# A change to a kernel

A Trainium2 kernel in raw Bass. Each change is traced through the code before it is run; then its result is given, and at the end why.

## The inputs

From the reference program:

~~~python
kernel_name = 'mk_recurrent_d1_jaxref_r4_5720d6'
~~~

The reference program's inputs, by name, type and shape:

~~~text
L0_attn_x: float32 [2, 2048, 256]
L0_attn_Ws: float32 [16, 256]
L0_attn_bs: float32 [16]
L0_attn_Wi: float32 [16, 256]
L0_attn_bi: float32 [16]
L0_attn_Wo: float32 [256, 16]
L0_attn_bo: float32 [256]
L0_attn_Wg: float32 [256, 256]
L0_attn_bg: float32 [256]
L0_attn_ln_w: float32 [256]
L0_attn_ln_b: float32 [256]
L0_attn_A: float32 [16, 16]
L0_ffn_input_ids: int32 [2, 128]
L0_ffn_gate_w: float32 [16, 256]
L0_ffn_gate_b: float32 [16]
L0_ffn_w13: float32 [16, 256, 256]
L0_ffn_w2: float32 [16, 256, 128]
L0_ffn_w13_s: float32 [256, 256]
L0_ffn_w2_s: float32 [256, 128]
~~~

## The kernel

This version passes the check below. Parts that the changes do not touch are left out, as marked.

~~~python
import concourse.bass as bass
from concourse import mybir
from contextlib import ExitStack
import numpy as np
SEG_TILES = (8, 16, 8)
TOKENS_PER_TILE, EXPERTS, CHOICES = 128, 16, 4
SEG_BLOCKS = tuple((n * TOKENS_PER_TILE * CHOICES + EXPERTS * (TOKENS_PER_TILE - 1)) // TOKENS_PER_TILE for n in SEG_TILES)
SEG_REGION = (0, 1, 0)
REGION_BLOCKS = (max(SEG_BLOCKS[0], SEG_BLOCKS[2]), SEG_BLOCKS[1])
def recurrent_gated_moe(nc: bass.Bass, x, w13t, w2t, router_wt, router_b, gate_wt, gate_b_row, state_wt, input_wt,
                        state_b, input_b, rec_at, out_wt, out_b_row, ln_w, ln_b, out, x_slots, y_slots):
    f32, f16, bf16, i32, u32 = (mybir.dt.float32, mybir.dt.float16, mybir.dt.bfloat16, mybir.dt.int32,
                                mybir.dt.uint32)
    ALU, ACT, AX = mybir.AluOpType, mybir.ActivationFunctionType, mybir.AxisListType
    P = 128
    T, D = x.shape
    KD = D // P
    NT = T // P
    E = router_wt.shape[2]
    N = rec_at.shape[0]
    F = w2t.shape[0]
# ... lines 22 to 35 left out
    NSEG = len(SEG_TILES)
# ... lines 37 to 39 left out
    PAIRS = [(s, b, min(2, SEG_BLOCKS[s] - b)) for s in range(NSEG) for b in range(0, SEG_BLOCKS[s], 2)]
    NPAIR = len(PAIRS)
    PAIR_END = [sum(p[0] <= s for p in PAIRS) for s in range(NSEG)]
    SEG_GROUPS = [range(TILE0[s] // GT, (TILE0[s] + SEG_TILES[s]) // GT) for s in range(NSEG)]
    seg_of_group = {g: s for s in range(NSEG) for g in SEG_GROUPS[s]}
    WG, W2 = KD * 2 * F, D
    WH = WG + W2
    WE = 2 * WH
    STAGES = 4
    SPLIT3 = ((0, 0), (0, 1), (1, 0))
    SLOTS = 3
    ORDER_E = (E, *range(E))
    MID = P - N
# ... lines 53 to 57 left out
    XB_RING, YS_RING, AHEAD = 6, 5, 5
# ... lines 59 to 62 left out
    with ctx:
        def sb(name, shape, dt=f32):
            return ctx.enter_context(nc.sbuf_tensor(name, shape, dt))
        def sem(name):
            return ctx.enter_context(nc.semaphore(name))
        w_all = sb("w_all", [P, E, WE], f16)
        w_shared = sb("w_shared", [P, WE], f16)
        mix_sb = sb("mix_sb", [P, NT, D])
        sh_hT = sb("sh_hT", [P, 2, T], f16)
        xn_parts = sb("xn_parts", [P, XN_RING, BT, 2, D], f16)
# ... lines 73 to 80 left out
        outw_p = x_flat[:, 0:G * D].bitcast(f16).rearrange("p (i g d) -> p i g d", i=2, g=G)
        r_at = G * D
        u_sb = x_flat[:, r_at:r_at + BW].rearrange("p (c j) -> p c j", j=L)
        H = [x_flat[:, r_at + (1 + i) * BW:r_at + (2 + i) * BW].rearrange("p (c j) -> p c j", j=L) for i in range(2)]
        H_p = x_flat[:, r_at + 3 * BW:r_at + 4 * BW].bitcast(f16).rearrange("p (i c j) -> p i c j", i=2, j=L)
        PW = 2 * 2 * D
        xn_f = sb("xn_f", [P, 2, BT, D])
        xn_flat = xn_f[:, :, :, :].rearrange("p r b d -> p (r b d)")
        xg_T = xn_flat[:, 0:PW].bitcast(f16).rearrange("p (s w) -> p s w", s=2)
        silu_sb = xn_flat[:, PW:PW + 4 * F].rearrange("p (s b f) -> p s b f", s=2, b=2)
        h_sb = xn_flat[:, PW + 4 * F:PW + 8 * F].rearrange("p (s b f) -> p s b f", s=2, b=2)
        y_ring = sb("y_ring", [P, YS_RING, 2, D])
        xT_at = [mix_sb[:, (b + 1) * BT:(b + 2) * BT, :].rearrange("p n d -> p (n d)") for b in range(NB - 1)]
        xT_at.append(y_ring[:, :, :, :].rearrange("p r b d -> p (r b d)")[:, 0:BT * D])
        xT = [v.bitcast(f16).rearrange("p (i k t) -> p i k t", i=2, k=KD) for v in xT_at]
        w_stage = sb("w_stage", [P, STAGES, WH])
        st_flat = w_stage[:, :, :].rearrange("p s w -> p (s w)")
        x_blk = st_flat[:, 0:XB_RING * PW // 2].bitcast(f16).rearrange("p (r b w) -> p r b w", r=XB_RING, b=2)
# ... lines 99 to 105 stand in the diff
            at[0] += width
            assert at[0] <= 6 * D
            v = v if dt is f32 else v.bitcast(dt)
            return v.rearrange(pattern, **dims) if pattern else v
        gate_f = scratch_of(KD * D, "p (k d) -> p k d", k=KD)
        state_f = scratch_of(2 * KD * N, "p (i k n) -> p i k n", i=2, k=KD)
        state_rep = scratch_of(KD * G * N, "p (k g n) -> p k g n", k=KD, g=G)
        state_sum = scratch_of(KD * N, "p (k n) -> p k n", k=KD)
        state_w = scratch_of(KD * N, "p (k n) -> p k n", k=KD)
        lnb_rep = scratch_of(KD * P, "p (k m) -> p k m", k=KD)
        gate_b = scratch_of(D)
        stats = sb("stats", [P, NT, 6])
        mean_var = sb("mean_var", [P, NT, 2])
        var2 = sb("var2", [P, 2, NT])
        rstd2 = sb("rstd2", [P, 2, NT])
        newton = sb("newton", [P, 2, NT])
# ... lines 122 to 124 left out
        ident_f, ident_h = sb("ident_f", [P, P]), sb("ident_h", [P, P], f16)
        shift_f = sb("shift_f", [P, P])
        before_h, ones_h = sb("before_h", [P, P], f16), sb("ones_h", [P, P], f16)
        tri_h = sb("tri_h", [E, 2, E], f16)
        pick_f = sb("pick_f", [NT, BT, P])
        ones_col, ones_row3 = sb("ones_col", [P, 1]), sb("ones_row3", [3, P], bf16)
        zero_h = sb("zero_h", [P, 2 * D], f16)
        lnw_sb, lnb_sb = sb("lnw_sb", [P, KD]), sb("lnb_sb", [P, KD])
        router_f, router_p = sb("router_f", [P, KD, E]), sb("router_p", [P, 2, KD, E], f16)
        router_bias = sb("router_bias", [P, E])
        gate_p = sb("gate_p", [P, 2, KD, D], f16)
        gate_bias = sb("gate_bias", [P, D])
        state_pad = sb("state_pad", [P, 2, KD, 2 * P - N], f16)
# ... lines 138 to 142 left out
        outw_f, outw_c = sb("outw_f", [P, D]), sb("outw_c", [P, 2, D], f16)
# ... lines 144 to 148 left out
        idx_h = sb("idx_h", [P, GT, TOPK], f16)
        iota_e, iota_blk = sb("iota_e", [P, E], f16), sb("iota_blk", [E, max(SEG_BLOCKS)])
        chosen = sb("chosen", [P, NT, TOPK, E], f16)
        chosen_2 = sb("chosen_2", [P, GT, 2, E], f16)
        chosen_any = sb("chosen_any", [P, NT, E], f16)
        count_i = sb("count_i", [E, 2], i32)
        nblk_f, nblk_h = sb("nblk_f", [E, 1]), sb("nblk_h", [E, P], f16)
        blk_start, blk_end = sb("blk_start", [P, E]), sb("blk_end", [E, 1])
        ended = sb("ended", [E, max(SEG_BLOCKS)])
        slot_e = sb("slot_e", [P, GT, E])
        picked = sb("picked", [P, GT, TOPK, E])
        q_sb = picked[:, :, :, :].rearrange("p n k e -> p (n k e)").rearrange("p (n d) -> p n d", n=FT)
        slot_f = sb("slot_f", [P, GT * TOPK])
        slot_u = sb("slot_u", [P, NT * TOPK], u32)
        expert_of = sb("expert_of", [1, NBLK + VL], i32)
        topk_w, norm = sb("topk_w", [P, NT, TOPK]), sb("norm", [P, NT])
        bank = [ctx.enter_context(nc.psum_tensor(f"bank{i}", [P, 512], f32)) for i in range(8)]
# ... lines 166 to 172 stand in the diff
        xs_view = [v.rearrange("(b p) w -> p b w", p=P) for v in x_slots]
        ys_view = [v.rearrange("(b p) d -> p b d", p=P) for v in y_slots]
        scores_flat = scores[:, :, :].rearrange("p n e -> p (n e)")
        Hv = [H_p[:, i, :, :].rearrange("p c j -> p (c j)") for i in range(2)]
        def rank_cols(g):
            return RANK[:, g % RANK_SETS * GT * E:(g % RANK_SETS + 1) * GT * E]
        x_in = [sem(f"x_in{i}") for i in range(X_RING)]
        router_in, rb_in, lnw_in, lnb_in = sem("router_in"), sem("rb_in"), sem("lnw_in"), sem("lnb_in")
        sb_in, ib_in, rec_in = sem("sb_in"), sem("ib_in"), sem("rec_in")
        gate_in, state_in, input_in = sem("gate_in"), sem("state_in"), sem("input_in")
        gb_in, ob_in, br_in = sem("gb_in"), sem("ob_in"), sem("bias_rows_in")
        outw_in, outw_placed = sem("outw_in"), sem("outw_placed")
        w_in = [sem(f"w_in{i}") for i in range(STAGES)]
        filled = [sem(f"filled{i}") for i in range(2)]
        x_slotted = [sem(f"x_slotted{s}") for s in range(NSEG)]
        xb_in = [sem(f"x_block_in{i}") for i in range(XB_RING)]
        y_out = [sem(f"y_out{i}") for i in range(YS_RING)]
        y_in = [sem(f"y_in{i}") for i in range(FIN_RING)]
        xf_in = [sem(f"x_fin_in{i}") for i in range(FIN_RING)]
        stored = sem("stored")
        zeroed, diagonal, shifted = sem("zeroed"), sem("diagonal"), sem("shifted")
        ones_set, before_set, tri_set, iota_set, pick_set = (sem("ones_set"), sem("before_set"), sem("tri_set"),
                                                             sem("iota_set"), sem("pick_set"))
        router_split, bn_done, bn_agg, scale_step, ratio_step = (sem("router_split"), sem("bn_done"), sem("bn_agg"),
                                                                 sem("scale_step"), sem("ratio_step"))
        x_lo, xT_lo, choose_step, any_done, blocks_step, slots_step = (
            sem("x_lo"), sem("xT_lo"), sem("choose_step"), sem("any_done"), sem("blocks_step"), sem("slots_step"))
        w_lo, sh_hidden, sh_lo, gate_pre = sem("w_lo"), sem("sh_hidden"), sem("sh_lo"), sem("gate_pre")
        gate_w_step, gate_b_step, state_step, state_b_step = (sem("gate_w_step"), sem("gate_b_step"), sem("state_step"),
                                                              sem("state_b_step"))
# ... lines 203 to 221 stand in the diff
            eng.wait_ge(s, 1)
            eng.sem_inc(s, -1)
        def differs(eng):
            eng.wait_ge(flag_step, 3)
            return eng.value_load(flag[0:1, 0:1], min_val=0, max_val=P * C)
        U_SLOT = 4
        SCAN0 = [U_SLOT + 4, U_SLOT + 4 + 25]
        CHECK, FALLBACK, PARTS = U_SLOT + 55, U_SLOT + 59, U_SLOT + 60
        UNIT_PAIR = (40, 44, 48, 52, 70, 74, 78, 82, 86)
        UNIT_SLOT = {SLOTS * p: c for c, p in enumerate(UNIT_PAIR)}
        def scan_place(slot):
            for p in range(2):
                at_ = slot - SCAN0[p]
                if 0 <= at_ < 24 and at_ % 3 < 2:
                    return p, at_ // 3 * 2 + at_ % 3
# ... lines 237 to 239 left out
        def y_landed(n):
            return 16 * (n // YS_RING + 1)
        block = ctx.enter_context(nc.Block())
        @block.sync
        def _(eng):
# ... lines 245 to 248 left out
            def load_weights(n):
# ... lines 250 to 253 left out
                eng.dma_start(w_stage[:, i, WG:WH], w2t[:, e_idx, :]).then_inc(w_in[i], 16)
# ... lines 255 to 271 left out
            def load_blocks(n):
                s, b, nb = PAIRS[n]
                if n == 0:
                    eng.wait_ge(w_lo, E + 1)
                if n >= XB_RING:
                    eng.wait_ge(pair_t, n - XB_RING + 1)
                eng.wait_ge(x_slotted[s], 16 * TOPK * SEG_TILES[s])
                eng.dma_start(x_blk[:, n % XB_RING, 0:nb, :], xs_view[SEG_REGION[s]][:, b:b + nb, :])\
                    .then_inc(xb_in[n % XB_RING], 16)
            def store_y(n):
                s, b, nb = PAIRS[n]
                eng.wait_ge(pair_y, n + 1)
                eng.dma_start(ys_view[s][:, b:b + nb, :], y_ring[:, n % YS_RING, 0:nb, :]).then_inc(y_out[n % YS_RING], 16)
# ... lines 285 to 295 left out
            def beside(slot):
                if slot == U_SLOT:
                    eng.wait_ge(x_normed, NB)
                    eng.wait_ge(outw_step, 3)
                    for g in range(G):
                        eng.dma_start(outw_p[g * N:(g + 1) * N, :, g, :],
                                      outw_c[g * N:(g + 1) * N, :, :]).then_inc(outw_placed, 16)
                if (c := unit_place(slot, -6)) is not None:
                    load_x_again(c)
                if (c := unit_place(slot, 14)) is not None:
                    store_out(c)
            for n in range(AHEAD):
                load_blocks(n)
            for n in range(NPAIR + 1):
                if n + AHEAD < NPAIR:
                    load_blocks(n + AHEAD)
                beside(SLOTS * n)
                beside(SLOTS * n + 1)
                if n >= 2:
                    store_y(n - 2)
                beside(SLOTS * n + 2)
            store_y(NPAIR - 1)
# ... lines 318 to 323 left out
        def _(eng):
            for t in (zero_h[:, :], ident_h[:, :], ident_f[:, :], shift_f[:, :], rec_bd[:, :], state_pad[:, :, :, :],
# ... lines 326 to 333 left out
            for j, (t, base) in enumerate(((ident_h, 0), (ident_f, 0), (shift_f, N))):
# ... lines 335 to 341 left out
            for j, cmp in enumerate((ALU.is_ge, ALU.is_gt)):
# ... lines 343 to 351 left out
            def slot_x(s):
                if s < 2:
                    eng.wait_ge(filled[s], 16)
                else:
                    eng.wait_ge(pair_t, PAIR_END[0])
                for n in range(TILE0[s], TILE0[s] + SEG_TILES[s]):
# ... lines 358 to 360 left out
                    for k in range(TOPK):
                        eng.indirect_dma_start(
                            out=x_slots[SEG_REGION[s]],
                            out_offset=bass.IndirectOffsetOnAxis(ap=slot_u[:, n * TOPK + k:n * TOPK + k + 1], axis=0),
                            in_=xn_parts[:, b % XN_RING, n % BT, :, :].rearrange("p i d -> p (i d)"),
                            in_offset=None).then_inc(x_slotted[s], 16)
            def gather_y(c):
                r, s = c % FIN_RING, max(s for s in range(NSEG) if TILE0[s] <= c * FT)
                if c * FT == TILE0[s]:
                    for n in range(PAIR_END[s] - YS_RING, PAIR_END[s]):
                        eng.wait_ge(y_out[n % YS_RING], y_landed(n))
# ... lines 372 to 375 left out
                for k in range(TOPK):
                    for j in range(FT):
                        n = c * FT + j
                        eng.indirect_dma_start(
                            out=fin_y[:, r, j, k, :], out_offset=None, in_=y_slots[s],
                            in_offset=bass.IndirectOffsetOnAxis(ap=slot_u[:, n * TOPK + k:n * TOPK + k + 1], axis=0))\
# ... lines 382 to 387 left out
        def _(eng):
            def transposed(s, src_of, n, signal):
                tb = TP[s][:, :].bitcast(f16)
                for j in range(n):
                    t = eng.transpose(tb[:, j * P:(j + 1) * P], src_of(j), ident_h[:, :])
# ... lines 393 to 400 left out
            def route_batch(b):
                order = [(pa, pw, k) for k in range(KD) for pa in range(2) for pw in range(2)]
# ... lines 403 to 406 left out
                for i in range(BT):
                    n = b * BT + i
                    for j, (pa, pw, k) in enumerate(order):
                        mm = eng.matmul(ROUTE[:, n * E:(n + 1) * E], xT[b][:, pa, k, i * P:(i + 1) * P],
                                        router_p[:, pw, k, :], start=j == 0, stop=j == len(order) - 1)
                mm.then_inc(logits, 1)
            def rank(g):
# ... lines 414 to 422 left out
                for i in range(GT - 1):
                    mm = eng.matmul(cols[:, (i + 1) * E:].rearrange("p (t e) -> p t e", e=E), ones_h[:, :],
                                    chosen_any[:, g * GT + i:g * GT + i + 1, :].to_broadcast([P, GT - 1 - i, E]),
                                    start=False, stop=i == GT - 2)
                mm.then_inc(ranked, 1)
            def block_counts(s):
                first, last = TILE0[s], TILE0[s] + SEG_TILES[s] - 1
                eng.wait_ge(any_done, last // GT + 1)
                for n in range(first, last + 1):
                    mm = eng.matmul(SMALL[0:E, AT_COUNT:AT_COUNT + 1], chosen_any[:, n, :], ones_h[:, 0:1],
                                    start=n == first, stop=n == last)
                mm.then_inc(blocks_mm, 1)
# ... lines 435 to 444 left out
            def bias_products():
                eng.wait_ge(state_step, 2)
                eng.wait_ge(lnb_in, 16)
                for k in range(KD):
                    mm = eng.matmul(GATE[:, D:D + 1], state_rep[:, k, :, :].rearrange("p g n -> p (g n)"),
                                    lnb_sb[:, k:k + 1], start=k == 0, stop=k == KD - 1)
                mm.then_inc(state_b_mm, 1)
                eng.wait_ge(gate_b_step, 1)
                eng.wait_ge(gate_in, 16)
                for k in range(KD):
                    mm = eng.matmul(GATE[:, 0:D], lnb_rep[:, k, :], gate_f[:, k, :], start=k == 0, stop=k == KD - 1)
                mm.then_inc(gate_b_mm, 1)
            def state_input(b):
                if b == 0:
                    eng.wait_ge(state_step, KD + 4)
                steps = [(k, pz, pw) for k in range(KD) for pz, pw in SPLIT3]
                for j, (k, pz, pw) in enumerate(steps):
                    mm = eng.matmul(U[:, :], state_pad[:, pw, k, MID - b * N:MID - b * N + P], xT[b][:, pz, k, :],
                                    start=b == 0 and j == 0, stop=b == NB - 1 and j == len(steps) - 1)
                mm.then_inc(u_mm, 1)
            def gates(b, half):
                if b == 0 and half == 0:
                    eng.wait_ge(gate_w_step, KD + 2)
                    eng.wait_ge(gate_b_step, 2)
                    eng.wait_ge(state_b_step, 2)
                else:
                    eng.wait_ge(gate_pre, 2 * b + half)
                for i2 in range(2):
                    i = half * 2 + i2
                    steps = [(k, pz, pw) for k in range(KD) for pz, pw in SPLIT3]
                    for j, (k, pz, pw) in enumerate(steps):
                        mm = eng.matmul(GATE[:, i2 * D:(i2 + 1) * D], xT[b][:, pz, k, i * P:(i + 1) * P],
                                        gate_p[:, pw, k, :], start=j == 0, stop=j == len(steps) - 1)
                mm.then_inc(gate_mm, 1)
            def shared_up(b):
# ... lines 480 to 484 left out
                for half, bk, signal in ((0, SG, sh_up_g), (1, SU, sh_up_u)):
                    steps = [(k, px, pw) for k in range(KD) for px, pw in SPLIT3]
                    for j, (k, px, pw) in enumerate(steps):
                        at_w = pw * WH + (2 * k + half) * F
                        mm = eng.matmul(bk[:, :], w_shared[:, at_w:at_w + F], xT[b][:, px, k, :], start=j == 0,
                                        stop=j == len(steps) - 1)
                    mm.then_inc(signal, 1)
# ... lines 492 to 521 left out
                if b + 2 < NB:
                    route_batch(b + 2)
                state_input(b)
                if b == 4:
                    block_starts(1)
                if b == 6:
                    block_starts(2)
                gates(b, 1)
            expert_value = {}
            def load_experts(b0):
                values = nc.values_load_multi_w_load_instructions(
                    expert_of[0:1, b0:b0 + VL], engines=[eng.engine], min_val=0, max_val=E - 1,
                    skip_runtime_bounds_check_because="a count of at most E experts, clamped to E - 1 on the chip")[1]
                for i, v in enumerate(values):
                    expert_value[b0 + i] = v
            def pair_x(n):
# ... lines 538 to 544 stand in the diff
                    eng.wait_ge(xT_lo, NB)
                transposed(n % 2, lambda j: x_blk[:, n % XB_RING, j // 4, (j % 4) * P:(j % 4 + 1) * P], 4 * nb, pair_t)
# ... lines 547 to 553 stand in the diff
                    b = BLK0[s] + b0 + j
# ... lines 555 to 584 stand in the diff
            def ratio_rows():
                eng.wait_ge(ratio_step, 3 * NG)
                eng.wait_ge(diagonal, 2)
                eng.wait_ge(gate_pre, 2 * NB)
                eng.transpose(GATE[0:NT, 0:P], z_ratio[:, :], ident_f[:, :]).then_inc(zr_t, 1)
            def ratio_wide():
                eng.wait_ge(zr_copied, 1)
                eng.wait_ge(pick_set, BT)
                for i in range(BT):
                    mm = eng.matmul(GATE[:, i * P:(i + 1) * P], pick_f[:, i, :], zr_T[:, :], start=True, stop=True)
                mm.then_inc(zr_mm, 1)
            bank_use = [0]
            def scan_step(p, j):
                sp, first = SP[bank_use[0] % 2], p == 0 and j == 0
                if first:
                    eng.wait_ge(u_made, 1)
# ... lines 601 to 612 left out
            def scan_shift(p):
                eng.wait_ge(tanh_done, (p + 1) * L)
                eng.matmul(SP[bank_use[0] % 2][:, 0:1], shift_f[:, :], H[p][:, C - 1:C, L - 1], start=True,
                           stop=True).then_inc(scan_mm, 1)
                bank_use[0] += 1
            def scan_check():
                eng.wait_ge(flag_step, 2)
                eng.matmul(SP[bank_use[0] % 2][0:1, 0:1], differ_max[:, :], ones_col[:, :], start=True,
                           stop=True).then_inc(flag_mm, 1)
            def general_recurrence():
                v = differs(eng)
                with eng.If(v != 0):
                    with eng.Fori(0, PASSES):
                        for j in range(L):
                            eng.matmul(SP[0][:, 0:C], ident_f[:, :], u_sb[:, :, j], start=True, stop=False)
                            h = H[1][:, :, j - 1] if j else start[1][:, :]
                            eng.matmul(SP[0][:, 0:C], rec_bd[:, :], h, start=False, stop=True).then_inc(fb_sum, 1)
                            take(eng, fb_state)
                        eng.matmul(SP[1][:, 0:1], shift_f[:, :], H[1][:, C - 1:C, L - 1], start=True, stop=True)\
# ... lines 632 to 635 left out
            def out_mix(n):
                ob, g, i = SP[n % 2], n // BT, n % BT
# ... lines 638 to 647 left out
                for j, (ph, pw) in enumerate(SPLIT3):
                    eng.matmul(ob[:, 0:D], Hv[ph][:, i * P:(i + 1) * P], outw_p[:, pw, g, :], start=j == 0, stop=False)
                eng.matmul(ob[:, 0:D], ones_row3[:, :], bias_rows[:, :], start=False, stop=True)
                for j, (ph, pw) in enumerate(SPLIT3):
                    mm = eng.matmul(ob[:, D:2 * D], sh_hT[:, ph, n * P:(n + 1) * P],
                                    w_shared[:, pw * WH + WG:pw * WH + WG + W2], start=j == 0, stop=j == 2)
                mm.then_inc(mix_mm, 1)
            def beside(slot):
                if slot == 1:
                    ratio_rows()
                if slot == 3:
                    ratio_wide()
                if (place := scan_place(slot)) is not None:
                    scan_step(*place)
                if slot in (SCAN0[0] + 24, SCAN0[1] + 24):
                    scan_shift(int(slot == SCAN0[1] + 24))
                if slot == CHECK:
                    scan_check()
                if slot == FALLBACK:
                    general_recurrence()
                for j in range(FT):
                    if (c := unit_place(slot, j)) is not None:
                        out_mix(c * FT + j)
            pair_x(0)
            pair_x(1)
            eng.wait_ge(scored, NB)
            eng.wait_ge(slots_step, 4 * NG)
            eng.wait_ge(blocks_step, 8 * NSEG)
            pair_up(0)
            for n in range(NPAIR + 1):
                if n + 2 < NPAIR:
                    pair_x(n + 2)
                beside(SLOTS * n)
# ... lines 681 to 688 stand in the diff
            for c in range(len(UNIT_PAIR), NU):
                for j in range(FT):
                    out_mix(c * FT + j)
        @block.vector
        def _(eng):
            def norm_stats(b):
                eng.wait_ge(x_in[b % X_RING], 16 * (b // X_RING + 1))
                for n in range(b * BT, (b + 1) * BT):
                    eng.bn_stats(stats[:, n, :], x_ring[:, b % X_RING, n % BT, :]).then_inc(bn_done, 1)
                for n in range(b * BT, (b + 1) * BT):
                    eng.wait_ge(bn_done, n + 1)
                    eng.bn_aggr(mean_var[:, n, :], stats[:, n, :]).then_inc(bn_agg, 1)
            def norm_scale(g):
                r, base = slice(g * GT, (g + 1) * GT), SCALE_STEPS * g
                v, y, t = mean_var[:, r, 1], rstd2[:, :, r], newton[:, :, r]
                eng.wait_ge(bn_agg, (g + 1) * GT)
                eng.tensor_scalar(var2[:, 0, r], v, 1.0, EPS, ALU.mult, ALU.add).then_inc(scale_step, 1)
                eng.tensor_scalar(var2[:, 1, r], v, 1.0 + EPS, EPS * EPS, ALU.mult, ALU.add).then_inc(scale_step, 1)
# ... lines 707 to 736 left out
            def x_transposed(b):
                eng.wait_ge(x_t, 2 * b + 2)
                eng.tensor_copy(xT[b][:, 1, :, :], TP[1][:, :].bitcast(f16).rearrange("p (k t) -> p k t", k=KD))\
# ... lines 740 to 815 left out
            def weights_low(n):
                e_idx, st = ORDER_E[n], w_stage[:, n % STAGES, :]
                dst = w_shared[:, :] if e_idx == E else w_all[:, e_idx, :]
                eng.wait_ge(w_hi, n + 1)
                eng.scalar_tensor_tensor(out=dst[:, WH:WE], in0=st, scalar=WS, in1=dst[:, 0:WH], op0=ALU.mult,
                                         op1=ALU.subtract).then_inc(w_lo, 1)
            def state_weights():
# ... lines 823 to 828 left out
                eng.tensor_copy(state_rep[:, :, :, :],
                                state_sum[:, :, None, :].to_broadcast([P, KD, G, N])).then_inc(state_step, 1)
                for k in range(KD):
                    eng.tensor_scalar(state_w[:, k, :], state_sum[:, k, :], lnw_sb[:, k:k + 1], WS, ALU.mult,
                                      ALU.mult).then_inc(state_step, 1)
                eng.wait_ge(state_step, 2 + KD)
                eng.tensor_copy(state_pad[:, 0, :, MID:P], state_w[:, :, :]).then_inc(state_step, 1)
                eng.wait_ge(state_step, 3 + KD)
                eng.tensor_tensor(state_pad[:, 1, :, MID:P], state_w[:, :, :], state_pad[:, 0, :, MID:P],
                                  ALU.subtract).then_inc(state_step, 1)
            def gate_weights():
                eng.wait_ge(lnb_in, 16)
                eng.tensor_copy(lnb_rep[:, :, :], lnb_sb[:, :, None].to_broadcast([P, KD, P])).then_inc(gate_b_step, 1)
# ... lines 842 to 846 left out
                for k in range(KD):
                    eng.tensor_scalar(gate_f[:, k, :], gate_f[:, k, :], lnw_sb[:, k:k + 1], WS, ALU.mult,
                                      ALU.mult).then_inc(gate_w_step, 1)
                eng.wait_ge(gate_w_step, KD)
                eng.tensor_copy(gate_p[:, 0, :, :], gate_f[:, :, :]).then_inc(gate_w_step, 1)
                eng.wait_ge(gate_w_step, KD + 1)
# ... lines 853 to 877 left out
            def shared_hidden(b):
# ... lines 879 to 883 left out
                eng.scalar_tensor_tensor(out=sh_h[:, :], in0=SU[:, :], scalar=DESCALE, in1=sh_silu[:, :],
# ... lines 885 to 889 left out
            def gates(b, half):
                eng.wait_ge(gate_mm, 2 * b + half + 1)
                if half == 0:
                    eng.wait_ge(ratio_step, 3 * (b // 2 + 1))
                if b == 0 and half == 0:
                    eng.wait_ge(gate_b_step, 3)
                for i2 in range(2):
                    n = b * BT + half * 2 + i2
# ... lines 898 to 1007 left out
            def scan_shift(p):
                sp = SP[(p * (L + 1) + L) % 2]
# ... lines 1010 to 1013 left out
            def scan_check():
                sp = SP[(2 * (L + 1)) % 2]
# ... lines 1016 to 1021 left out
            def general_recurrence():
                v = differs(eng)
                with eng.If(v != 0):
                    with eng.Fori(0, PASSES):
                        take(eng, fb_next)
                        eng.tensor_copy(start[1][:, 1:C], H[1][:, 0:C - 1, L - 1])
                        eng.tensor_copy(start[1][:, 0:1], SP[1][:, 0:1]).then_inc(fb_copied, 1)
                    take(eng, fb_end_dve)
            def state_parts():
                eng.wait_ge(h_hi_state, 1)
                eng.scalar_tensor_tensor(out=H_p[:, 1, :, :], in0=H[1][:, :, :], scalar=XS, in1=H_p[:, 0, :, :],
                                         op0=ALU.mult, op1=ALU.subtract).then_inc(h_lo_state, 1)
            def pair_up(n):
                nb = PAIRS[n][2]
                gv = GU[n % 2][:, :].rearrange("p (b f) -> p b f", b=2)
                eng.wait_ge(pair_silu, n + 1)
                if n >= 2:
                    eng.wait_ge(pair_lo, n - 1)
                eng.scalar_tensor_tensor(out=h_sb[:, n % 2, 0:nb, :], in0=gv[:, 0:nb, F:2 * F], scalar=DESCALE,
                                         in1=silu_sb[:, n % 2, 0:nb, :], op0=ALU.mult, op1=ALU.mult).then_inc(pair_hidden, 1)
            def pair_split(n):
                nb = PAIRS[n][2]
# ... lines 1044 to 1056 stand in the diff
                    eng.wait_ge(gate_done, 2 * NB)
                eng.scalar_tensor_tensor(out=mix_sb[:, n, :], in0=mix_sb[:, n, :], scalar=1.0, in1=SP[n % 2][:, 0:D],
                                         op0=ALU.add, op1=ALU.mult).then_inc(mix_gated, 1)
                eng.wait_ge(mix_gated, n + 1)
                eng.wait_ge(q_done, n + 1)
                eng.scalar_tensor_tensor(out=mix_sb[:, n, :], in0=mix_sb[:, n, :], scalar=0.5 * DESCALE,
                                         in1=q_sb[:, n % FT, :], op0=ALU.mult, op1=ALU.add).then_inc(mix_done, 1)
            def combine(c, k):
                r = c % FIN_RING
                if k == 0:
                    eng.wait_ge(y_in[r], 16 * FT * TOPK * (c // FIN_RING + 1))
                    if c == 0:
                        eng.wait_ge(weights_step, 12)
                    if c >= FIN_RING:
                        eng.wait_ge(product, c - FIN_RING + 1)
                for j in range(FT):
# ... lines 1073 to 1077 left out
                    eng.scalar_tensor_tensor(out=acc, in0=fin_y[:, r, j, k, :], scalar=topk_w[:, n, k:k + 1],
                                             in1=SP[n % 2][:, D:2 * D] if k == 0 else acc, op0=ALU.mult,
# ... lines 1080 to 1089 left out
            def beside(slot):
                if slot == 1:
                    ratio_copied()
                if slot == U_SLOT:
                    u_ratio()
                if slot in (6, 9, 12, 15):
                    pick_weights(slot // 3 - 2)
                if slot == 18:
                    route_weights()
                if slot in (SCAN0[0] + 24, SCAN0[1] + 24):
                    scan_shift(int(slot == SCAN0[1] + 24))
                if slot == CHECK:
                    scan_check()
                if slot == FALLBACK:
                    general_recurrence()
                if slot == PARTS:
                    state_parts()
                for j in range(FT):
                    if (c := unit_place(slot, 1 + j)) is not None:
                        out_mix(c * FT + j)
                for k in range(TOPK):
                    if (c := unit_place(slot, 4 + k)) is not None:
                        combine(c, k)
                if (c := unit_place(slot, 10)) is not None:
# ... lines 1114 to 1129 stand in the diff
                if SLOTS * UNIT_PAIR[c] + 4 + k >= SLOTS * (NPAIR + 1):
                    combine(c, k)
            for c in range(len(UNIT_PAIR), NU):
                for j in range(FT):
                    out_mix(c * FT + j)
                for k in range(TOPK):
                    combine(c, k)
                if c - 1 >= 0 and SLOTS * (UNIT_PAIR + (NPAIR,) * NU)[c - 1] + 10 >= SLOTS * (NPAIR + 1):
                    multiply(c - 1)
                    add_x(c - 1)
            multiply(NU - 1)
            add_x(NU - 1)
        @block.scalar
        def _(eng):
            eng.dma_start(router_f[:, :, :], router_wt).then_inc(router_in, 16)
            eng.dma_start(router_bias[:, :], router_b.broadcast_to([P, E])).then_inc(rb_in, 16)
# ... lines 1146 to 1155 left out
            def x_norm(b):
# ... lines 1157 to 1167 left out
                eng.activation(xn_parts[:, b % XN_RING, :, 0, :], xn_f[:, b % 2, :, :], ACT.Copy).then_inc(x_hi, 1)
            def x_transposed(b):
                eng.wait_ge(x_t, 2 * b + 1)
                if b == NB - 3:
                    eng.wait_ge(state_step, KD + 4)
                    eng.wait_ge(state_b_step, 2)
                    eng.wait_ge(gate_w_step, KD + 2)
                    eng.wait_ge(gate_b_step, 3)
                eng.activation(xT[b][:, 0, :, :], TP[0][:, :].bitcast(f16).rearrange("p (k t) -> p k t", k=KD),
                               ACT.Copy).then_inc(xT_hi, 1)
            def x_low_transposed(b):
                eng.wait_ge(x_t, 2 * b + 2)
                eng.activation(xT[b][:, 1, :, :], TP[1][:, :].bitcast(f16).rearrange("p (k t) -> p k t", k=KD),
                               ACT.Copy).then_inc(xT_lo, 1)
# ... lines 1182 to 1185 left out
            def weights_high(n):
                e_idx, i = ORDER_E[n], n % STAGES
                dst = w_shared[:, :] if e_idx == E else w_all[:, e_idx, :]
                eng.wait_ge(w_in[i], 32 * (n // STAGES + 1))
                eng.activation(dst[:, 0:WH], w_stage[:, i, :], ACT.Copy, scale=WS).then_inc(w_hi, 1)
            def shared_up(b):
# ... lines 1192 to 1194 left out
                eng.activation(sh_silu[:, :], SG[:, :], ACT.Silu, scale=DESCALE).then_inc(sh_silu_done, 1)
            def shared_hidden(b):
                eng.wait_ge(sh_hidden, b + 1)
                eng.activation(sh_hT[:, 0, b * BW:(b + 1) * BW], sh_h[:, :], ACT.Copy).then_inc(sh_hi, 1)
            def gates(b, half):
                n = b * BT + half * 2
                eng.wait_ge(gate_pre, 2 * b + half + 1)
# ... lines 1202 to 1229 left out
            def ratio_wide():
                eng.wait_ge(zr_mm, 1)
                eng.activation(H[0][:, :, :].rearrange("p c j -> p (c j)"), GATE[:, :], ACT.Copy).then_inc(zr_wide, 1)
# ... lines 1233 to 1237 left out
            def scan_step(p, j):
                eng.wait_ge(scan_mm, p * (L + 1) + j + 1)
                eng.activation(H[p][:, :, j], SP[(p * (L + 1) + j) % 2][:, 0:C], ACT.Tanh).then_inc(tanh_done, 1)
            def general_recurrence():
                v = differs(eng)
                with eng.If(v != 0):
                    with eng.Fori(0, PASSES):
                        for j in range(L):
                            take(eng, fb_sum)
                            eng.activation(H[1][:, :, j], SP[0][:, 0:C], ACT.Tanh).then_inc(fb_state, 1)
                    take(eng, fb_end_act)
            def pair_x(n):
                w = 4 * PAIRS[n][2] * P
                eng.wait_ge(pair_t, n + 1)
                if n >= 2:
# ... lines 1253 to 1259 stand in the diff
                eng.wait_ge(pair_gu, n + 1)
                if n >= 2:
                    eng.wait_ge(pair_hidden, n - 1)
                eng.activation(silu_sb[:, n % 2, 0:nb, :], gv[:, 0:nb, 0:F], ACT.Silu, scale=DESCALE).then_inc(pair_silu, 1)
            def pair_split(n):
# ... lines 1265 to 1271 stand in the diff
            def pair_y_out(n):
                nb = PAIRS[n][2]
# ... lines 1274 to 1280 stand in the diff
                eng.wait_ge(xf_in[r], 16 * (n // FT // FIN_RING + 1))
                if n == 0:
                    eng.wait_ge(weights_step, 8)
                if n >= FT:
                    eng.wait_ge(mix_done, n - FT + 1)
                eng.activation(q_sb[:, n % FT, :], x_fin[:, r, n % FT, :], ACT.Identity, bias=q_bias[:, n:n + 1],
                               scale=rstd2[:, 0, n:n + 1]).then_inc(q_done, 1)
            def silu(c):
                s = fin_sum[:, c % FIN_RING, :, :]
                eng.wait_ge(combined, FT * TOPK * (c + 1))
                eng.activation(s, s, ACT.Silu, scale=1.0 / WS).then_inc(silu_done, 1)
            def beside(slot):
                if slot == 3:
                    ratio_wide()
                if slot == U_SLOT + 1:
                    u_done()
                if (place := scan_place(slot)) is not None:
                    scan_step(*place)
                if slot == FALLBACK:
                    general_recurrence()
                if slot == PARTS:
                    eng.wait_ge(flag_step, 3)
                    eng.activation(H_p[:, 0, :, :], H[1][:, :, :], ACT.Copy, scale=XS).then_inc(h_hi_state, 1)
                for j in range(FT):
                    if (c := unit_place(slot, j)) is not None:
                        quiet_x(c * FT + j)
# ... lines 1307 to 1317 stand in the diff
                    pair_up(n + 1)
                    pair_split(n + 1)
                beside(SLOTS * n + 1)
                beside(SLOTS * n + 2)
                if n >= 1:
                    pair_y_out(n - 1)
            for c in range(len(UNIT_PAIR), NU):
                for j in range(FT):
                    quiet_x(c * FT + j)
                if SLOTS * (UNIT_PAIR + (NPAIR,) * NU)[c - 1] + 9 >= SLOTS * (NPAIR + 1):
                    silu(c - 1)
            silu(NU - 1)
def kernel(**inputs):
    import concourse.bacc as bacc
    from concourse.bass_utils import run_bass_kernel_spmd
    a = {k: np.asarray(v) for k, v in inputs.items()}
    P = 128
    B, S, D = a["L0_attn_x"].shape
# ... lines 1336 to 1339 left out
    n_e, gu, _ = w13.shape
    n = a["L0_attn_A"].shape[0]
    arrays = {
        "x": a["L0_attn_x"].reshape(B * S, D),
        "w13t": w13.reshape(n_e, gu, D // P, P).transpose(3, 0, 2, 1).reshape(P, n_e, (D // P) * gu),
# ... lines 1345 to 1363 left out
    x_slots = [nc.dram_tensor(f"x_slots{i}", (n * P, 2 * D), mybir.dt.float16, kind="Internal").ap()
               for i, n in enumerate(REGION_BLOCKS)]
    y_slots = [nc.dram_tensor(f"y_slots{i}", (n * P, D), mybir.dt.float32, kind="Internal").ap()
               for i, n in enumerate(SEG_BLOCKS)]
# ... lines 1368 to 1370 left out
~~~

## The check

Each version is built for the chip and then run in the instruction-level simulator with its race detector on. The run must end, and the outputs must be finite and agree with the reference within bounds. A version can fail by a data race, a semaphore race, a deadlock, NaN or inf, wrong values, a read of memory that it has not written, or a refusal by the build. The simulator fills memory that was never written with NaN and refuses most reads of bytes that still belong to an earlier tile.

## Change 1, to the kernel above

~~~diff
--- before.py
+++ after.py
@@ -99,7 +99,6 @@
         sh_silu = sb("sh_silu", [P, BW])
         sh_h = sb("sh_h", [P, BW])
         h_parts = sh_h[:, :].bitcast(f16).rearrange("p (s b i f) -> p s b i f", s=2, b=2, i=2)
-        hT_sb = sh_silu[:, :].bitcast(f16).rearrange("p (s b i f) -> p s b i f", s=2, b=2, i=2)
         scratch, at = mix_sb[:, NT - 6:NT, :].rearrange("p n d -> p (n d)"), [0]
         def scratch_of(width, pattern=None, dt=f32, **dims):
             v = scratch[:, at[0]:at[0] + width]
@@ -166,7 +165,7 @@
         TP, ROUTE, RANK, SG, SU, U, GATE = [bank[0], bank[1]], bank[2], bank[3], bank[4], bank[5], bank[6], bank[7]
         RANK_SETS, SMALL = 3, bank[3]
         AT_COUNT, AT_START, AT_END, AT_ENDED = 384, 392, 410, 412
-        GU, HT, YP, SP = [bank[2], bank[3]], bank[4], bank[5], [bank[6], bank[7]]
+        GU, YP, SP = [bank[2], bank[3]], [bank[4], bank[5]], [bank[6], bank[7]]
         x_view = x.rearrange("(n p) d -> p n d", p=P)
         o_view = out.rearrange("(n p) d -> p n d", p=P)
         xs_fill = [v.rearrange("(p b) w -> p b w", p=P) for v in x_slots]
@@ -203,19 +202,20 @@
         out_b_step, outw_step, weights_step = sem("out_b_step"), sem("outw_step"), sem("weights_step")
         zr_copied, u_scaled, scan_carry, flag_step, h_lo_state = (sem("zr_copied"), sem("u_scaled"), sem("scan_carry"),
                                                                   sem("flag_step"), sem("h_lo_state"))
-        pair_hidden, pair_lo, pair_hT = sem("pair_hidden"), sem("pair_lo"), sem("pair_hT")
+        pair_hidden, pair_lo = sem("pair_hidden"), sem("pair_lo")
         mix_gated, mix_done, combined, product, summed = (sem("mix_gated"), sem("mix_done"), sem("combined"),
                                                           sem("product"), sem("summed"))
         x_normed, x_hi, xT_hi, scored = sem("x_normed"), sem("x_hi"), sem("xT_hi"), sem("scored")
         w_hi, sh_silu_done, sh_hi, gate_done = sem("w_hi"), sem("sh_silu_done"), sem("sh_hi"), sem("gate_done")
         zr_wide, u_made, tanh_done, h_hi_state = sem("zr_wide"), sem("u_made"), sem("tanh_done"), sem("h_hi_state")
-        pair_xT, pair_silu, pair_hi, pair_y = sem("pair_xT"), sem("pair_silu"), sem("pair_hi"), sem("pair_y")
+        pair_silu, pair_hi, pair_y = sem("pair_silu"), sem("pair_hi"), sem("pair_y")
+        pair_xT = [sem("pair_xT_even"), sem("pair_xT_odd")]
         q_done, silu_done = sem("q_done"), sem("silu_done")
         x_t, logits, ranked, blocks_mm = sem("x_t"), sem("logits"), sem("ranked"), sem("blocks_mm")
         sh_up_g, sh_up_u, gate_mm, u_mm = sem("sh_up_g"), sem("sh_up_u"), sem("gate_mm"), sem("u_mm")
         state_b_mm, gate_b_mm, zr_t, zr_mm = sem("state_b_mm"), sem("gate_b_mm"), sem("zr_t"), sem("zr_mm")
         scan_mm, flag_mm, mix_mm = sem("scan_mm"), sem("flag_mm"), sem("mix_mm")
-        pair_t, pair_gu, pair_ht, pair_down = sem("pair_t"), sem("pair_gu"), sem("pair_ht"), sem("pair_down")
+        pair_t, pair_gu, pair_down = sem("pair_t"), sem("pair_gu"), sem("pair_down")
         fb_sum, fb_state, fb_next, fb_copied, fb_end_act, fb_end_dve = (
             sem(f"fb_{k}") for k in ("sum", "state", "next", "copied", "end_act", "end_dve"))
         def take(eng, s):
@@ -538,7 +538,7 @@
                 nb = PAIRS[n][2]
                 eng.wait_ge(xb_in[n % XB_RING], 16 * (n // XB_RING + 1))
                 if n >= 2:
-                    eng.wait_ge(pair_xT, n - 1)
+                    eng.wait_ge(pair_xT[n % 2], n // 2)
                 elif n == 0:
                     eng.wait_ge(xT_hi, NB)
                 else:
@@ -547,7 +547,7 @@
             def pair_up(n):
                 s, b0, nb = PAIRS[n]
                 gu = GU[n % 2]
-                eng.wait_ge(pair_xT, n + 1)
+                eng.wait_ge(pair_xT[n % 2], n // 2 + 1)
                 if n >= 2:
                     eng.wait_ge(pair_hidden, n - 1)
                 for j in range(nb):
@@ -555,30 +555,23 @@
                     if b % VL == 0:
                         load_experts(b)
                     steps = [(k, px, pw) for k in range(KD) for px, pw in SPLIT3]
-                    for i, (k, px, pw) in enumerate(steps):
-                        mm = eng.matmul(
-                            gu[:, j * 2 * F:(j + 1) * 2 * F],
-                            xg_T[:, n % 2, ((j * 2 + px) * KD + k) * P:((j * 2 + px) * KD + k + 1) * P],
-                            w_all[:, bass.ds(expert_value[b], 1), pw * WH + k * 2 * F:pw * WH + (k + 1) * 2 * F],
-                            start=i == 0, stop=i == len(steps) - 1)
+                    for half in range(2):
+                        for i, (k, px, pw) in enumerate(steps):
+                            at_w, at_x = pw * WH + (2 * k + half) * F, ((j * 2 + px) * KD + k) * P
+                            mm = eng.matmul(
+                                gu[:, (2 * j + half) * P:(2 * j + half + 1) * P],
+                                w_all[:, bass.ds(expert_value[b], 1), at_w:at_w + F],
+                                xg_T[:, n % 2, at_x:at_x + P], start=i == 0, stop=i == len(steps) - 1)
                 mm.then_inc(pair_gu, 1)
-            def pair_h(n):
-                tb = HT[:, :].bitcast(f16)
-                eng.wait_ge(pair_lo, n + 1)
-                if n:
-                    eng.wait_ge(pair_hT, n)
-                for q in range(2 * PAIRS[n][2]):
-                    t = eng.transpose(tb[:, q * P:(q + 1) * P], h_parts[:, n % 2, q // 2, q % 2, :], ident_h[:, :])
-                t.then_inc(pair_ht, 1)
             def pair_y_down(n):
                 s, b0, nb = PAIRS[n]
-                eng.wait_ge(pair_hT, n + 1)
-                if n:
-                    eng.wait_ge(pair_y, n)
+                eng.wait_ge(pair_lo, n + 1)
+                if n >= 2:
+                    eng.wait_ge(pair_y, n - 1)
                 for j in range(nb):
                     for i, (ph, pw) in enumerate(SPLIT3):
                         mm = eng.matmul(
-                            YP[:, j * D:(j + 1) * D], hT_sb[:, n % 2, j, ph, :],
+                            YP[n % 2][:, j * D:(j + 1) * D], h_parts[:, n % 2, j, ph, :],
                             w_all[:, bass.ds(expert_value[BLK0[s] + b0 + j], 1), pw * WH + WG:pw * WH + WG + W2],
                             start=i == 0, stop=i == 2)
                 mm.then_inc(pair_down, 1)
@@ -681,8 +674,6 @@
                 if n + 1 < NPAIR:
                     pair_up(n + 1)
                 beside(SLOTS * n + 1)
-                if n < NPAIR:
-                    pair_h(n)
                 beside(SLOTS * n + 2)
                 if n >= 1:
                     pair_y_down(n - 1)
@@ -1044,13 +1035,12 @@
                 eng.wait_ge(pair_hi, n + 1)
                 eng.tensor_tensor(h_parts[:, n % 2, 0:nb, 1, :], h_sb[:, n % 2, 0:nb, :], h_parts[:, n % 2, 0:nb, 0, :],
                                   ALU.subtract).then_inc(pair_lo, 1)
-            def pair_h(n):
-                w = 2 * PAIRS[n][2] * P
-                eng.wait_ge(pair_ht, n + 1)
+            def pair_x(n):
+                w = 4 * PAIRS[n][2] * P
+                eng.wait_ge(pair_t, n + 1)
                 if n >= 2:
-                    eng.wait_ge(pair_down, n - 1)
-                eng.tensor_copy(hT_sb[:, n % 2, :, :, :].rearrange("p b i f -> p (b i f)")[:, 0:w],
-                                HT[:, :].bitcast(f16)[:, 0:w]).then_inc(pair_hT, 1)
+                    eng.wait_ge(pair_gu, n - 1)
+                eng.tensor_copy(xg_T[:, n % 2, 0:w], TP[n % 2][:, :].bitcast(f16)[:, 0:w]).then_inc(pair_xT[n % 2], 1)
             def out_mix(n):
                 eng.wait_ge(mix_mm, n + 1)
                 if n == 0:
@@ -1114,16 +1104,17 @@
                     multiply(c)
                 if (c := unit_place(slot, 11)) is not None:
                     add_x(c)
+            pair_x(1)
             pair_up(0)
             pair_split(0)
             for n in range(NPAIR + 1):
+                if n + 2 < NPAIR and n % 2:
+                    pair_x(n + 2)
                 beside(SLOTS * n)
                 if n + 1 < NPAIR:
                     pair_up(n + 1)
                     pair_split(n + 1)
                 beside(SLOTS * n + 1)
-                if n < NPAIR:
-                    pair_h(n)
                 beside(SLOTS * n + 2)
             c = len(UNIT_PAIR) - 1
             for k in range(TOPK):
@@ -1253,7 +1244,8 @@
                     eng.wait_ge(pair_gu, n - 1)
                 else:
                     eng.wait_ge(x_lo, NB)
-                eng.activation(xg_T[:, n % 2, 0:w], TP[n % 2][:, :].bitcast(f16)[:, 0:w], ACT.Copy).then_inc(pair_xT, 1)
+                eng.activation(xg_T[:, n % 2, 0:w], TP[n % 2][:, :].bitcast(f16)[:, 0:w], ACT.Copy)\
+                    .then_inc(pair_xT[n % 2], 1)
             def pair_up(n):
                 nb = PAIRS[n][2]
                 gv = GU[n % 2][:, :].rearrange("p (b f) -> p b f", b=2)
@@ -1265,7 +1257,7 @@
                 nb = PAIRS[n][2]
                 eng.wait_ge(pair_hidden, n + 1)
                 if n >= 2:
-                    eng.wait_ge(pair_ht, n - 1)
+                    eng.wait_ge(pair_down, n - 1)
                 elif n == 0:
                     eng.wait_ge(sh_lo, NB)
                 eng.activation(h_parts[:, n % 2, 0:nb, 0, :], h_sb[:, n % 2, 0:nb, :], ACT.Copy).then_inc(pair_hi, 1)
@@ -1274,7 +1266,7 @@
                 eng.wait_ge(pair_down, n + 1)
                 if n >= YS_RING:
                     eng.wait_ge(y_out[n % YS_RING], y_landed(n - YS_RING))
-                eng.activation(y_ring[:, n % YS_RING, 0:nb, :].rearrange("p b d -> p (b d)"), YP[:, 0:nb * D],
+                eng.activation(y_ring[:, n % YS_RING, 0:nb, :].rearrange("p b d -> p (b d)"), YP[n % 2][:, 0:nb * D],
                                ACT.Copy).then_inc(pair_y, 1)
             def quiet_x(n):
                 r = n // FT % FIN_RING
@@ -1307,11 +1299,10 @@
                 if (c := unit_place(slot, 9)) is not None:
                     silu(c)
             pair_x(0)
-            pair_x(1)
             pair_up(0)
             pair_split(0)
             for n in range(NPAIR + 1):
-                if n + 2 < NPAIR:
+                if n + 2 < NPAIR and n % 2 == 0:
                     pair_x(n + 2)
                 beside(SLOTS * n)
                 if n + 1 < NPAIR:
~~~

### Trace

1. Hunks in order.
- Drops the view `hT_sb` of `sh_silu`.
- Banks: `HT` is removed. `YP` becomes banks 4 and 5, indexed by `n % 2`.
- Semaphores: `pair_hT` and `pair_ht` are removed. `pair_xT` splits into even and odd.
- PE `pair_x` and `pair_up` wait on `pair_xT[n % 2]`.
- PE `pair_up` swaps operands: `w_all[:, bass.ds(expert_value[b], 1), at_w:at_w + F]` becomes stationary and `xg_T` moving. The output is four P-wide column groups of `gu`.
- PE `pair_h` is removed. `pair_y_down` reads `h_parts` directly, waits `pair_lo >= n+1` and `pair_y >= n-1`, and writes `YP[n % 2]`.
- DVE `pair_h` is replaced by a DVE `pair_x` for odd pairs.
- ACT `pair_x` handles even pairs only. `pair_split` waits `pair_down >= n-1`. `pair_y_out` reads `YP[n % 2]`.

2. Sizes. SEG_BLOCKS = (4096+2032)//128 = 47, (8192+2032)//128 = 79, and 47, so NPAIR = 24+40+24 = 88. The old code wrote `gu[:, j*2F:(j+1)*2F]` for two blocks into 512 columns, so F = 128. `w = 4*nb*P` with index `((j*2+px)*KD+k)*P` gives KD = 2 and D = 256. `YP[n % 2][:, j*D:(j+1)*D]` ends at column 512, one bank.

3. Layout of the swapped product. Block j, half h lands at columns `(2j+h)*128`. The readers view `gv` as `(b f)` with b = 2, so `gv[:, j, 0:F]` is columns 256j to 256j+128 (half 0) and `F:2F` is half 1. `at_w = pw*WH + (2k+half)*F` selects the same columns as `shared_up`. The partitions now hold f and the columns hold tokens. Silu, product and split are elementwise, so `h_parts[:, s, j, ph, :]` is [f, token], which is what `hT_sb` held. The down matmul contracts over f as before, so the values agree.

4. PSUM flags. Four groups share one bank and run one after another. Each opens with `start=i == 0` and finishes its 6 steps before the next opens. The Trainium skill, PSUM — Partial Sum Buffer, states that a starting matmul clears only the written-bits over the bank and leaves the data, and that matmuls complete in program order. Finished groups keep their sums, and no two groups are open together.

5. Counts on `pair_xT`. ACT increments the even semaphore for pairs 0, 2, 4 and so on. DVE increments the odd one for pair 1 before the loop and for `n+2` when n is odd (3, 5, up to 87).
- PE `pair_up(n)` needs `n//2+1`: pair 0 needs even 1, pair 1 needs odd 1, pair 41 needs odd 21, pair 87 needs odd 44.
- PE `pair_x(n)` needs `n//2`: pair 2 needs even 1, the copy of pair 0 out of `TP[0]`, and pair 3 needs odd 1.
Each semaphore has a single producer engine, so no count is ambiguous.

6. First DVE write of `xg_T[:, 1]`. Does it need the `x_lo >= NB` wait that ACT had for n < 2? `xg_T` aliases `xn_f`: PW = 1024 fp32, so slot 1 is fp32 columns 512 to 1024. DVE `pair_x(1)` waits `pair_t >= 2`. PE `pair_x(1)` waited `xT_lo >= NB`, and PE `pair_x(0)` waited `xT_hi >= NB`. The last low transposes follow the writing of the low parts, which are the last readers of `xn_f`. The lines producing `x_lo` and `x_t` are left out; the printed chain through `xT_lo` gives the order.

7. Reuse of `h_parts` slot `n % 2`. Its previous reader is now PE `pair_y_down(n-2)`, done at `pair_down = n-1`. ACT `pair_split(n)` waits exactly that. DVE `pair_split(n)` waits `pair_hi >= n+1` and inherits it.

8. Can that new wait be met? ACT issues `pair_split(n+1)` in trip n and needs `pair_down >= n`, which is `pair_y_down(n-1)`, issued by PE at the end of its trip n. The needs of `pair_y_down(n-1)`:
- `pair_lo >= n`, from DVE `pair_split(n-1)` in trip n-2.
- `pair_y >= n-2`, from ACT `pair_y_out(n-3)` at the end of trip n-2.
Both come earlier. But PE also runs `beside(3n+1)` and `beside(3n+2)` ahead of `pair_y_down(n-1)`, whereas the old `pair_h` signal came from the previous trip. On ACT, `beside(3n+1)` stands after `pair_split(n+1)`.

9. Does PE `beside(3n+2)` depend on ACT or DVE `beside(3n+1)`? `scan_place` with `SCAN0[0] = 8` gives steps at `at_ % 3 < 2`, so slots 8, 9, 11, 12, 14 and so on, which are 2 and 0 mod 3. The step at slot 11 (trip 3, 3n+2) needs the tanh of slot 9, which ACT issues in `beside(3n)` before `pair_split`, so pass 0 closes.

For pass 1, `SCAN0[1] = 33`, so the steps sit at slots 33, 34, 36, 37, which are 0 and 1 mod 3.
- Slot 34 needs the tanh of slot 33, issued before the split.
- Slot 35 has no step.
- The shift for pass 0 is at slot 32 (3·10+2) and needs `tanh_done >= L`, from slot 8+22 = 30, which is earlier.
- The shift for pass 1 is at slot 57 (3·19) and needs slot 55 of trip 18.

10. Other slots.
- CHECK = 59 (3·19+2): PE waits `flag_step >= 2`. DVE reaches `scan_check` in its `beside(59)`, after `pair_split(20)`. That waits `pair_hi >= 21`, from ACT `pair_split(20)` in trip 19. ACT there waits `pair_down >= 19`, which is `pair_y_down(18)`, and PE issues it after `beside(59)` in trip 19.
- If the first two `flag_step` increments come from DVE `scan_check`, the loop PE → DVE → ACT → PE is closed. The body of DVE `scan_check` is left out. `differs` waits for 3, so one increment follows `flag_mm` and two precede it.
- Slot 8, in trip 2, waits `u_made >= 1` from ACT slot 5, in trip 1, which closes.
The cycle at slot 59 cannot be confirmed from printed lines, since DVE `scan_shift` at slot 57 is also left out and might give those increments.

11. Legality of the new stationary operand. `expert_value[b]` comes from `values_load_multi_w_load_instructions`, so `bass.ds(expert_value[b], 1)` puts the start address in a register. Until now every register-offset operand was the moving one, and every stationary operand had a static address. The slice also carries a size-1 middle dimension: [128, 1, 128]. The stationary operand goes through a separate LDWEIGHTS, which the PE may pull ahead of matmuls, as the Trainium skill, TensorE: Matmul & The Clock Gate, states. The Trainium skill does not say whether LDWEIGHTS accepts a register-held address. The passing code paid an extra transpose and copy per pair to keep expert weights on the moving side, which suggests a restriction.

12. Banks 4 and 5. These were SG and SU. The first write of `YP[0]` follows `pair_lo >= 1`, then `pair_hi >= 1`, then `sh_lo >= NB`, so the shared-expert reads are finished. Reuse is guarded by `pair_y >= n-1`, the copy of pair n-2.

13. Weighing. Values, counts and buffer reuse close. Two suspicions remain. The register-addressed stationary operand would be met at build time, before anything runs, but no printed rule forbids it. The wait cycle at slot 59 is printed on three of its four edges: PE `scan_check` before `pair_y_down(18)`, ACT `pair_split(20)` needing it, and DVE `beside(59)` behind `pair_split(20)`. It would hang on every schedule. The forecast is a deadlock at slot 59, with a build refusal of the dynamic weights as the main alternative.

Verdict before the run: it deadlocks (chance of passing: 10 in 100).

### Result

The version deadlocked.

~~~text
DeadlockException: Deadlock detected!
simulate(): machine quiescent with 14 timeline(s) still parked — deadlock:
  Core 0: ACT waits for PE, PE waits for DVE, DVE waits for ACT.
  The program has branches, so an instruction said to be still to come may never run.
  Core 0: ACT is stuck at I-19800 (Activation, kernel.py:1263): pair_down (Sem222) is 18 and must be >= 19. PE I-6003 (Matmult, kernel.py:573) would add 1, but comes 11 instructions after I-5971, where PE is stuck; 69 more instructions would add to it.
  Core 0: PE is stuck at I-5971 (Matmult, kernel.py:613): flag_step (Sem177) is 0 and must be >= 2. DVE I-18295 (TensorTensor, kernel.py:1008) would add 1, but comes 1 instruction after I-18293, where DVE is stuck; 2 more instructions would add to it.
  Core 0: DVE is stuck at I-18293 (TensorTensor, kernel.py:1036): pair_hi (Sem199) is 20 and must be >= 21. ACT I-19800 
~~~

## Trying a fix

Step 10 found it: at slot 59 PE lacks `flag_step` 2, DVE `pair_hi` 21 and ACT `pair_down` 19, with PE's `pair_y_down(18)` behind its `scan_check`. The repair must issue `pair_y_down(n - 1)` before `beside(SLOTS * n + 2)`; the DVE and ACT waits stay.

~~~diff
--- before.py
+++ after.py
@@ -675,7 +675,7 @@
                     pair_up(n + 1)
                 beside(SLOTS * n + 1)
-                beside(SLOTS * n + 2)
                 if n >= 1:
                     pair_y_down(n - 1)
+                beside(SLOTS * n + 2)
             for c in range(len(UNIT_PAIR), NU):
                 for j in range(FT):
~~~

In trip 19 `pair_y_down(18)` needs `pair_lo` 19 and `pair_y` 17, both produced in trip 17, so `pair_down` reaches 19 before PE waits on `flag_step`. Counts, buffers and register loads keep their order. The printed work in `beside(SLOTS * n + 1)` needs only earlier signals. What remains is a fault after trip 19, such as wrong values or a left-out wait; that seems unlikely. Chance of passing: 87 in 100.

The patched version passed the check.

The run confirms the reorder: this simulation ends with outputs within bounds; the patched version was not run on a chip. The patch cures the fault, since PE now raises `pair_down` before the slot that waits on `flag_step`, and no wait is removed. The "must" of the try was too strong: an order that breaks another edge of the cycle could serve too. The patch gives up one freedom: PE's work in `beside(SLOTS * n + 2)` now queues behind the waits of `pair_y_down(n - 1)`. `beside(SLOTS * n + 1)` still stands ahead of it, and the printed waits show no such cycle there; the waits inside PE `scan_step` and `out_mix` are not all printed, so for those the try rested on left-out lines.

## Why change 1 failed

The rule comes from the code: a wait can be met only if its producer is not queued behind a wait that needs, directly or through other engines, work queued behind this one. The change made ACT `pair_split` wait on `pair_down`, which PE raised after all three side slots of the trip.

In the passing kernel ACT `pair_split(20)` waited `pair_ht >= 19`, raised by `pair_h(18)` in PE trip 18, before slot 59.

A chip would hang too (not run): the Trainium skill, Debugging Trainium Hangs, names unsatisfiable semaphore waits as a cause of hangs.

The trace in hindsight. Step 10 decided it, though it rested on left-out DVE lines. The message settles its doubt: `flag_step` is still 0 after slot 57, so DVE `scan_shift` added nothing, and the increment of `flag_step` that the message names comes after the stuck DVE instruction. Step 11 was a guess ("suggests a restriction"): the build accepted the register-addressed stationary `w_all` slice, and the patched version keeps it. Steps 6 and 9 also leaned on left-out lines, the producers of `x_lo` and `x_t` and the waits inside PE `scan_step`; the patched version passed with those orders in the simulator.

To carry over. When a wait is moved to a semaphore that its producer engine raises later in its queue, list every wait the producer passes before that increment, including one-off side work such as `beside(slot)`, and check whether any depends, directly or through another engine, on work queued behind the new wait.
